# Re-staging of the routing steps in the fused program's tail, and a separate gate-row semaphore in the experts pipeline

A Trainium2 kernel in raw Bass, reviewed for correctness before it was run.

## The reference

~~~python
import numpy as np
import jax
import jax.numpy as jnp
def _softmax(x, axis=-1):
    return jax.nn.softmax(x, axis=axis)
def _gelu(x):
    return jax.nn.gelu(x, approximate=True)
def _silu(x):
    return jax.nn.silu(x)
def _sigmoid(x):
    return jax.nn.sigmoid(x)
def _layernorm(x, axis=-1, eps=1e-05):
    m = jnp.mean(x, axis=axis, keepdims=True)
    v = jnp.var(x, axis=axis, keepdims=True)
    return (x - m) / jnp.sqrt(v + eps)
def _scatter_add(tgt, idx, src, axis=0):
    return tgt.at[idx].add(src)
def _segment_sum(src, seg, n):
    return jax.ops.segment_sum(src, seg, n)
kernel_name = 'mk_adaln_d1_jaxref_r4_be863a'
def setup_inputs(seed: int=0):
    np.random.seed(seed)
    _w = jnp.asarray
    def _L0_attn_setup():
        import jax, jax.numpy as jnp
        import numpy as np
        HIDDEN = 256
        D_INNER = 512
        DT_RANK = 64
        STATE = 16
        KCONV = 4
        def _selective_scan(u, delta, A, B, C):
            deltaA = jnp.exp(delta[..., None] * A)
            dBu = (delta * u)[..., None] * B[:, :, None, :]
            deltaA_t = jnp.moveaxis(deltaA, 1, 0)
            dBu_t = jnp.moveaxis(dBu, 1, 0)
            C_t = jnp.moveaxis(C, 1, 0)
            def step(h, inp):
                dA_i, dBu_i, C_i = inp
                h = dA_i * h + dBu_i
                y = jnp.einsum('bdn,bn->bd', h, C_i)
                return (h, y)
            h0 = jnp.zeros(u.shape[:1] + u.shape[2:] + (A.shape[1],), dtype=u.dtype)
            _, ys = jax.lax.scan(step, h0, (deltaA_t, dBu_t, C_t))
            return jnp.moveaxis(ys, 0, 1)
        key = jax.random.key(seed)
        ks = jax.random.split(key, 9)
        s = lambda k, shape, sc=0.02: jax.random.normal(k, shape, dtype=jnp.float32) * sc
        return {'x': jax.random.normal(ks[0], (2, 256, HIDDEN), dtype=jnp.float32), 'in_proj_w': s(ks[1], (2 * D_INNER, HIDDEN)), 'conv_w': s(ks[2], (D_INNER, 1, KCONV), 0.2), 'conv_b': s(ks[3], (D_INNER,), 0.1), 'x_proj_w': s(ks[4], (DT_RANK + 2 * STATE, D_INNER)), 'dt_proj_w': s(ks[5], (D_INNER, DT_RANK), 0.1), 'dt_proj_b': s(ks[6], (D_INNER,), 0.1), 'A_log': s(ks[7], (D_INNER, STATE), 0.5), 'out_proj_w': s(ks[8], (HIDDEN, D_INNER))}
    _L0_attn_in = _L0_attn_setup()
    def _L0_ffn_setup():
        import jax, jax.numpy as jnp
        from jax import lax
        import numpy as np
        D = 256
        N = 8
        K = 2
        KS = 1
        H = 2 * D
        B, S = (2, 256)
        def _moe(x_BSD, Wg_DN, Wl1_ND2H, Wl2_NHD):
            b, s, d = x_BSD.shape
            x_MD = x_BSD.reshape(b * s, d)
            Nr = N - KS
            s_raw_MN = x_MD @ Wg_DN
            routed = jax.nn.softmax(s_raw_MN[:, :Nr].astype(jnp.float32), axis=-1)
            shared = jax.nn.softmax(s_raw_MN[:, Nr:].astype(jnp.float32), axis=-1)
            _, idx_MK = lax.top_k(routed, K - KS)
            mask = jnp.sum(jax.nn.one_hot(idx_MK, Nr, dtype=jnp.float32), axis=1)
            sel = routed * mask
            routed_n = sel / jnp.sum(sel, axis=-1, keepdims=True)
            shared_n = shared / jnp.sum(shared, axis=-1, keepdims=True)
            gates_MN = jnp.concatenate([routed_n, shared_n], axis=-1).astype(x_MD.dtype)
            def step(y_MD, inp):
                w1_D2H, w2_HD, g_M = inp
                z = x_MD @ w1_D2H
                a, bgate = jnp.split(z, 2, axis=-1)
                h = jax.nn.silu(bgate) * a
                return (y_MD + g_M[:, None] * (h @ w2_HD), None)
            y0 = jnp.zeros_like(x_MD)
            y_MD, _ = lax.scan(step, y0, (Wl1_ND2H, Wl2_NHD, gates_MN.T))
            return y_MD.reshape(b, s, d)
        key = jax.random.key(seed)
        k1, k2, k3, k4 = jax.random.split(key, 4)
        scale = 1.0 / np.sqrt(D).astype(np.float32)
        x = jax.random.normal(k1, (B, S, D), dtype=jnp.float32)
        Wg = jax.random.normal(k2, (D, N), dtype=jnp.float32) * scale
        Wl1 = jax.random.normal(k3, (N, D, 2 * H), dtype=jnp.float32) * scale
        Wl2 = jax.random.normal(k4, (N, H, D), dtype=jnp.float32) * scale
        return {'x_BSD': x, 'Wg_DN': Wg, 'Wl1_ND2H': Wl1, 'Wl2_NHD': Wl2}
    _L0_ffn_in = _L0_ffn_setup()
    _L0_c = _w((lambda *s: np.random.randn(*s).astype(np.float32) * 0.05)(4, 256))
    _L0_wmod = _w((lambda *s: np.random.randn(*s).astype(np.float32) * 0.05)(256, 6 * 256) * 256 ** (-0.5))
    _d = {'L0_attn_x': _L0_attn_in['x'], 'L0_attn_in_proj_w': _L0_attn_in['in_proj_w'], 'L0_attn_conv_w': _L0_attn_in['conv_w'], 'L0_attn_conv_b': _L0_attn_in['conv_b'], 'L0_attn_x_proj_w': _L0_attn_in['x_proj_w'], 'L0_attn_dt_proj_w': _L0_attn_in['dt_proj_w'], 'L0_attn_dt_proj_b': _L0_attn_in['dt_proj_b'], 'L0_attn_A_log': _L0_attn_in['A_log'], 'L0_attn_out_proj_w': _L0_attn_in['out_proj_w'], 'L0_ffn_Wg_DN': _L0_ffn_in['Wg_DN'], 'L0_ffn_Wl1_ND2H': _L0_ffn_in['Wl1_ND2H'], 'L0_ffn_Wl2_NHD': _L0_ffn_in['Wl2_NHD'], 'L0_c': _L0_c, 'L0_wmod': _L0_wmod}
    _x0 = _d['L0_attn_x']
    _d['L0_attn_x'] = jax.random.normal(jax.random.fold_in(jax.random.key(seed), 1), (4, 2048, 256), dtype=_x0.dtype)
    del _x0
    return _d
def reference(L0_attn_x, L0_attn_in_proj_w, L0_attn_conv_w, L0_attn_conv_b, L0_attn_x_proj_w, L0_attn_dt_proj_w, L0_attn_dt_proj_b, L0_attn_A_log, L0_attn_out_proj_w, L0_ffn_Wg_DN, L0_ffn_Wl1_ND2H, L0_ffn_Wl2_NHD, L0_c, L0_wmod):
    def _L0_attn_ref(x, in_proj_w, conv_w, conv_b, x_proj_w, dt_proj_w, dt_proj_b, A_log, out_proj_w):
        import jax, jax.numpy as jnp
        import numpy as np
        HIDDEN = 256
        D_INNER = 512
        DT_RANK = 64
        STATE = 16
        KCONV = 4
        def _selective_scan(u, delta, A, B, C):
            deltaA = jnp.exp(delta[..., None] * A)
            dBu = (delta * u)[..., None] * B[:, :, None, :]
            deltaA_t = jnp.moveaxis(deltaA, 1, 0)
            dBu_t = jnp.moveaxis(dBu, 1, 0)
            C_t = jnp.moveaxis(C, 1, 0)
            def step(h, inp):
                dA_i, dBu_i, C_i = inp
                h = dA_i * h + dBu_i
                y = jnp.einsum('bdn,bn->bd', h, C_i)
                return (h, y)
            h0 = jnp.zeros(u.shape[:1] + u.shape[2:] + (A.shape[1],), dtype=u.dtype)
            _, ys = jax.lax.scan(step, h0, (deltaA_t, dBu_t, C_t))
            return jnp.moveaxis(ys, 0, 1)
        b, l, _ = x.shape
        xr = x @ in_proj_w.T
        xs, res = jnp.split(xr, 2, axis=-1)
        xc = jnp.moveaxis(xs, 1, 2)
        xc = jax.lax.conv_general_dilated(xc, conv_w, window_strides=(1,), padding=[(KCONV - 1, 0)], feature_group_count=D_INNER, dimension_numbers=('NCH', 'OIH', 'NCH'))
        xc = xc + conv_b[None, :, None]
        xs = jnp.moveaxis(xc, 2, 1)
        xs = jax.nn.silu(xs)
        x_dbl = xs @ x_proj_w.T
        dt, B, C = jnp.split(x_dbl, [DT_RANK, DT_RANK + STATE], axis=-1)
        delta = jax.nn.softplus(dt @ dt_proj_w.T + dt_proj_b)
        A = -jnp.exp(A_log.astype(jnp.float32))
        y = _selective_scan(xs, delta, A, B, C)
        y = y * jax.nn.silu(res)
        return y @ out_proj_w.T
    def _L0_ffn_ref(x_BSD, Wg_DN, Wl1_ND2H, Wl2_NHD):
        import jax, jax.numpy as jnp
        from jax import lax
        import numpy as np
        D = 256
        N = 8
        K = 2
        KS = 1
        H = 2 * D
        B, S = (2, 256)
        def _moe(x_BSD, Wg_DN, Wl1_ND2H, Wl2_NHD):
            b, s, d = x_BSD.shape
            x_MD = x_BSD.reshape(b * s, d)
            Nr = N - KS
            s_raw_MN = x_MD @ Wg_DN
            routed = jax.nn.softmax(s_raw_MN[:, :Nr].astype(jnp.float32), axis=-1)
            shared = jax.nn.softmax(s_raw_MN[:, Nr:].astype(jnp.float32), axis=-1)
            _, idx_MK = lax.top_k(routed, K - KS)
            mask = jnp.sum(jax.nn.one_hot(idx_MK, Nr, dtype=jnp.float32), axis=1)
            sel = routed * mask
            routed_n = sel / jnp.sum(sel, axis=-1, keepdims=True)
            shared_n = shared / jnp.sum(shared, axis=-1, keepdims=True)
            gates_MN = jnp.concatenate([routed_n, shared_n], axis=-1).astype(x_MD.dtype)
            def step(y_MD, inp):
                w1_D2H, w2_HD, g_M = inp
                z = x_MD @ w1_D2H
                a, bgate = jnp.split(z, 2, axis=-1)
                h = jax.nn.silu(bgate) * a
                return (y_MD + g_M[:, None] * (h @ w2_HD), None)
            y0 = jnp.zeros_like(x_MD)
            y_MD, _ = lax.scan(step, y0, (Wl1_ND2H, Wl2_NHD, gates_MN.T))
            return y_MD.reshape(b, s, d)
        return _moe(x_BSD, Wg_DN, Wl1_ND2H, Wl2_NHD)
    x = L0_attn_x
    mod = (_silu(L0_c) @ L0_wmod).reshape(L0_c.shape[0], 6, 1, -1)
    sa, ca, ga, sb, cb, gb = (mod[:, 0], mod[:, 1], mod[:, 2], mod[:, 3], mod[:, 4], mod[:, 5])
    ga = (2 * (ga >= 0) - 1) * jnp.maximum(jnp.abs(ga), 0.25)
    gb = (2 * (gb >= 0) - 1) * jnp.maximum(jnp.abs(gb), 0.25)
    h = _layernorm(x, axis=-1) * (1 + ca) + sa
    x = x + ga * _L0_attn_ref(h, L0_attn_in_proj_w, L0_attn_conv_w, L0_attn_conv_b, L0_attn_x_proj_w, L0_attn_dt_proj_w, L0_attn_dt_proj_b, L0_attn_A_log, L0_attn_out_proj_w)
    h = _layernorm(x, axis=-1) * (1 + cb) + sb
    x = x + gb * _L0_ffn_ref(h, L0_ffn_Wg_DN, L0_ffn_Wl1_ND2H, L0_ffn_Wl2_NHD)
    return x
_drawn_inputs = setup_inputs
def setup_inputs(seed=0):
    import zlib
    import numpy as np
    out = dict(_drawn_inputs(seed))
    spreads = {}
    factors = {}
    for name, (base, spread) in spreads.items():
        noise = np.random.default_rng([zlib.crc32(name.encode()), seed]).standard_normal(out[name].shape)
        drawn = base * np.exp(spread * noise) if base else spread * noise
        out[name] = jnp.asarray(drawn.astype(out[name].dtype))
    for name, factor in factors.items():
        out[name] = (out[name] * factor).astype(out[name].dtype)
    return out
~~~

## The kernel before

This version passed the check below.

Parts that the change does not touch are left out, as marked.

~~~python
import math
from contextlib import ExitStack
import concourse.bass as bass
from concourse import mybir
F32 = mybir.dt.float32
I32 = mybir.dt.int32
ALU = mybir.AluOpType
ACT = mybir.ActivationFunctionType
AX_X = mybir.AxisListType.X
P = 128
BATCH, SEQ, D = 4, 2048, 256
DI, DT_RANK, STATE, KCONV = 512, 64, 16, 4
NEXP, H = 8, 512
NR = NEXP - 1
T = 512
NCHUNK = BATCH * SEQ // T
CPB = SEQ // T
TT = T // P
KD = D // P
KI = DI // P
DS = 32
NSET = DI // DS
NF = P // DS
NG = STATE // NF
SPC = P // DS
RING = 8
ABANK = 3
NBANK = 3
EPS = 1e-5
BIG = 3.4028234e38
LINEAR = 40.0
NTILE = BATCH * SEQ // P
SLOT_TILES = NTILE + NR - 1
DT_ROWS = DT_RANK + 1
PROJ = DT_ROWS + 2 * STATE
SHARED_SETS = (2, 5, 7, 10, 13, 15)
UBUF = 2
OWN_SETS = tuple(s for s in range(NSET) if s not in SHARED_SETS)
EMPTY = 1 << 20
GR = 8
EARLY_TILES = NTILE - TT
EARLY_GROUPS = [range(g, min(g + GR, EARLY_TILES)) for g in range(0, EARLY_TILES, GR)]
PACK = BATCH * SEQ * 2
# ... lines 44 to 46 left out
class Room:
    def __init__(self, *parts):
        self.parts = [[part, 0] for part in parts]
    def take(self, shape, dt=F32):
# ... lines 51 to 70 left out
def fused_program(nc, ins, t, bc_dram, wout_dram, w2_dram, mod_dram, gb_dram, rows_dram, logits_dram):
# ... lines 72 to 74 left out
    with ExitStack() as ctx:
        sem = lambda n: ctx.enter_context(nc.semaphore(n))
        sb = lambda n, s: ctx.enter_context(nc.sbuf_tensor(n, s, F32))
        ps = lambda n, s: ctx.enter_context(nc.psum_tensor(n, s, F32))
# ... lines 79 to 147 left out
        N_OWN, N_SHARED = len(OWN_SETS), len(SHARED_SETS)
        SECOND = 0
# ... lines 150 to 220 left out
        FIRST_TRANSFERS = [("D", 0), ("D", 1), ("D", 2), ("U", 2), ("D", 3)]
        START = [("T", 0), ("T", 1), ("XS", 0), ("XS", 1), ("XS", 2), ("XS", 3), ("CV", 0), ("CV", 1), ("CV", 2), ("CV", 3), ("XP", 0),
                 ("DT", 0), ("DT", 1), ("DB", 0), ("DT", 2), ("DT", 3), ("DB", 1), ("RS", 0), ("DB", 2), ("RS", 1), ("DB", 3), ("RS", 2), ("RS", 3)]
        ACT_READS = ("T", "XS", "CV", "RS", "XP", "DT", "T2", "RB", "GL", "B")
# ... lines 225 to 230 left out
        FRONT = ("T", "XS", "CV", "RS", "XP", "DT", "DB")
# ... lines 232 to 239 left out
        VECTOR = ("SUM", "OP", "DB", "A", "Y")
# ... lines 241 to 274 left out
        def _(sp):
# ... lines 276 to 392 left out
            sp.dma_start(mod_dram.rearrange("w b d -> b w d"), rows[:, 0::3]).then_inc(mod_stored, 16)
            sp.dma_start(gb_dram, rows[:, 3]).then_inc(mod_stored, 16)
            hold(sp, bc_kept, 16, held)
            load_rep(b_rep, 0, 0, b_loaded)
# ... lines 397 to 424 left out
        def _(pe):
# ... lines 426 to 562 left out
            bodies(pe, body)
            def count(i):
                r = parts[i]
                pe.wait_ge(onehot, i + 1)
                if i == 0:
                    pe.wait_ge(consts, 11)
                nc.tensor.matmul(flat(r.total), ones, flat(r.one), start=True, stop=True).then_inc(counted, 1)
                nc.tensor.matmul(flat(r.prefix), below, flat(r.one), start=True, stop=True).then_inc(counted, 1)
            def place(g):
                pe.wait_ge(id_ready, g + 1)
                pe.wait_ge(lane_ready, g + 1)
                for n, j in enumerate(groups[g]):
                    last = nc.tensor.matmul(placed, at_lane[:, g % 2, n, :], sel[:, g % 2, n, :], start=(j == 0), stop=(j == NTILE - 1))
                last.then_inc(placed_made, 1)
            PLACES = {("OP", 0): [(count, 0)], ("GL", 0): [], ("B", 3): [(place, 0), (count, 1)], ("A", 0): [(place, 1)], ("A", 1): [(place, 2)],
                      ("A", 2): [(place, 3)], ("A", 3): [(place, 4), (place, 5)], ("Y", 0): [(place, 6), (place, 7)]}
            for c in (NCHUNK, NCHUNK + 1):
                for g, off in items:
                    if off < 0 and is_there(g, off, c):
                        group(g, off, c, c % 2)
                        if off == -1 and c == NCHUNK:
                            for step, n in PLACES.get(g, []):
                                step(n)
            pe.wait_ge(id_ready, len(groups))
            pe.wait_ge(lane_ready, len(groups))
            for n, j in enumerate(groups[-1]):
                last = nc.tensor.matmul(placed, at_lane[:, (len(groups) - 1) % 2, n, :], sel[:, (len(groups) - 1) % 2, n, :], start=False, stop=(j == NTILE - 1))
            last.then_inc(all_placed, 1)
        @block.scalar
        def _(act):
            zeros = t["w_x"][:, :, DT_RANK:DT_RANK + 1].to_broadcast([P, KI, KCONV - 1])
            def halo(f, m):
                act.wait_ge(conv_made, KI * f)
                nc.scalar.activation(xpad[:, :, 0:KCONV - 1], zeros if m == 0 else xpad[:, :, T:T + KCONV - 1], ACT.Copy).then_inc(halo_ready, 1)
            def group(g, f, m, first=False):
                kind, j = g
                half, b = m % 2, f // CPB
                second = known(f) and f == 1
                ps_ = read_bank(act, g, f)
                if kind == "T":
                    if j == 0:
                        act.wait_ge(turned, KD * (f + 1))
                    nc.scalar.activation(hT[:, j, :], ps_[:, :], ACT.Identity, scale=t["ca"][:, j, bass.ds(b, 1)],
                                         bias=t["sa"][:, j, bass.ds(b, 1)]).then_inc(hT_ready, 1)
                elif kind == "XS":
                    if j == 0 and not first:
                        act.wait_ge(halo_ready, f)
                    nc.scalar.activation(xpad[:, j, KCONV - 1:], ps_[:, :], ACT.Copy).then_inc(xs_ready, 1)
                elif kind == "RS":
                    if j == 0 and not first and not second:
                        act.wait_ge(out_made, 2 * (f - 1))
                    nc.scalar.activation(res[:, half, j, :], ps_[:, :], ACT.Copy).then_inc(res_pre, 1)
                elif kind == "CV":
                    if j == 0 and not first and not second:
                        act.wait_ge(u_made, N_OWN * (f - 1))
                        for i in range(UBUF):
                            act.wait_ge(urep_loaded[i], 16 * NF * (N_SHARED // UBUF) * (f - 1))
                    nc.scalar.activation(us[:, half, j, :], ps_[:, :], ACT.Identity, bias=t["cb"][:, j:j + 1]).then_inc(us_pre, 1)
                elif kind == "XP":
                    if not first:
                        act.wait_ge(db_made, KI * f)
                        act.wait_ge(bc_kept, 16 * f)
                    nc.scalar.activation(xdbl[:, :], ps_[0:PROJ, :], ACT.Identity, bias=t["ident"][0:PROJ, DT_RANK:DT_RANK + 1]).then_inc(xdbl_ready, 1)
                elif kind == "DT":
                    if not first:
                        for q in range(SPC):
                            act.wait_ge(drep_loaded[q], 16 * NF * (KI * (f - 1) + j + 1))
                        act.wait_ge(du_ready, 2 * (f - 1) + j // 2 + 1)
                    nc.scalar.activation(delta[:, j, :], ps_[:, :], ACT.Exp).then_inc(exp_ready, 1)
                elif kind == "T2":
                    if j == 0:
                        act.wait_ge(turned2, KD * (f + 1))
                    nc.scalar.activation(h2T[:, j, :], ps_[:, :], ACT.Identity, scale=t["cb2"][:, j, bass.ds(b, 1)],
                                         bias=t["sb2"][:, j, bass.ds(b, 1)]).then_inc(h2T_ready, 1)
                elif kind == "RB":
                    nc.scalar.activation(hid[:, 2 + j, :], ps_[:, :], ACT.Copy).then_inc(back_kept, 1)
# ... lines 639 to 683 left out
            def lump(kind, f, m):
# ... lines 685 to 700 left out
                elif kind == "HALO":
                    halo(f, m)
            def do(item, c, m):
                g, off = item
                f = c + off
# ... lines 706 to 719 left out
            def exps(c, s, m):
                q = s % SPC
                act.wait_ge(drep_loaded[q], 16 * NF * (KI * c + s // SPC + 1))
                for g in range(NG):
# ... lines 724 to 738 left out
                    if known(c) and c == 0 and s <= SECOND:
                        if u == NG * SECOND + NG - 1:
                            second_input()
                            for item in [item for n in range(SECOND + 1) for part in evict[n] for item in part]:
                                do(item, c, m)
                        continue
                    for item in evict[s][g]:
                        do(item, c, m)
            def second_input():
                halo(1, 1)
                normalize(1)
                for g, off in [item for s in range(NSET) for part in evict[s] for item in part]:
                    if off == 2 and g in early:
                        group(g, 1, 1)
# ... lines 753 to 764 left out
            for g in START:
# ... lines 766 to 771 left out
                if g[0] in ACT_READS:
                    group(g, 0, 0, first=True)
                if g[0] == "DT" and g[1] % 2:
                    logs(0, g[1] // 2)
            bodies(act, body)
            save(NCHUNK - 1, NSET - 1)
            def route_exp(i):
                act.wait_ge(shifted, i + 1)
                nc.scalar.activation(parts[i].ex, parts[i].ex, ACT.Exp).then_inc(exped, 1)
            route_exp(0)
            for item in [item for s in range(NSET) for part in evict[s] for item in part]:
                if item[1] == -1 or item[0][0] == "SRS":
                    do(item, NCHUNK, 0)
                    if item[0] == ("B", 1):
                        route_exp(1)
        @block.vector
        def _(dve):
            def layernorm(f):
                if known(f) and f == 1:
                    dve.wait_ge(stats_ready, 1)
                    dve.wait_ge(second_loaded, 16)
                else:
                    dve.wait_ge(x_loaded, 16 if known(f) and f == 0 else 16 * f)
                rows_in = n2 if known(f) and f == 1 else xin
                for tt in range(TT):
                    last = nc.vector.bn_stats(stats[:, tt, :], rows_in[:, tt, :])
# ... lines 798 to 872 left out
            def accumulate(f, j):
# ... lines 874 to 880 left out
                last.then_inc(acc_ready, 1)
            def do(item, c, m):
                (kind, j), off = item
                f = c + off
# ... lines 885 to 916 left out
            nc.vector.tensor_copy(t["sa"][:], cols_ps[:, 0:KD, :])
            nc.vector.tensor_scalar(t["ca"][:], cols_ps[:, KD:2 * KD, :], 1.0, None, ALU.add).then_inc(cols_kept, 1)
            dve.wait_ge(w_loaded, 4 * 16)
            for j in range(KI):
                for k in range(KCONV):
                    last = nc.vector.tensor_scalar(t["w_conv"][:, j, k, :], t["ident"][:], cw[:, j, k:k + 1], None, ALU.mult)
            last.then_inc(made_conv, 1)
            dve.wait_ge(a_exp, 1)
            nc.vector.tensor_scalar(t["a"][:], t["a"][:], -1.0, None, ALU.mult).then_inc(a_ready, 1)
            layernorm(1)
            dve.wait_ge(rows_made, 1)
            nc.vector.tensor_copy(rows[:, 0::3], rows_ps[:, 0::3, :]).then_inc(rows_step, 1)
            dve.wait_ge(rows_step, 1)
            nc.vector.tensor_scalar(sign, rows[:, 0::3], 0.0, None, ALU.is_ge).then_inc(cols_kept, 1)
            nc.vector.scalar_tensor_tensor(out=size, in0=rows[:, 0::3], scalar=-1.0, in1=rows[:, 0::3], op0=ALU.mult, op1=ALU.max).then_inc(rows_step, 1)
            dve.wait_ge(rows_step, 2)
# ... lines 933 to 936 left out
            nc.vector.tensor_copy(t["sb2"][:], cols2_ps[:, 0:KD, :])
            nc.vector.tensor_scalar(t["cb2"][:], cols2_ps[:, KD:2 * KD, :], 1.0, None, ALU.add).then_inc(cols_kept, 1)
            for h in range(2):
                for j in range(2 * h, 2 * h + 2):
# ... lines 941 to 948 left out
            v = nc.vector
            def soften(i):
                r = parts[i]
                if i == 0:
                    dve.wait_ge(early_loaded, 16)
                else:
                    dve.wait_ge(logits_kept, NCHUNK)
                link(v.tensor_reduce(r.mx, r.logits[:, :, 0:NR], AX_X, ALU.max))
                v.tensor_tensor(r.ex, r.logits[:, :, 0:NR], r.mx.unsqueeze(2).to_broadcast([P, r.n, NR]), ALU.subtract).then_inc(shifted, 1)
            def choose(i):
                r = parts[i]
                wide = lambda x: x.unsqueeze(2).to_broadcast([P, r.n, NR])
                dve.wait_ge(exped, i + 1)
                link(v.tensor_reduce(r.ss, r.ex, AX_X, ALU.add))
                link(v.reciprocal(r.rs, r.ss))
                link(v.tensor_tensor(r.pr, r.ex, wide(r.rs), ALU.mult))
                link(v.tensor_reduce(r.pm, r.pr, AX_X, ALU.max))
                link(v.tensor_tensor(r.mask, r.pr, wide(r.pm), ALU.is_ge))
                if i == 0:
                    dve.wait_ge(consts, 11)
                link(v.tensor_tensor_scan(flat(r.cum), flat(r.keep_e), flat(r.mask), 0.0, ALU.mult, ALU.add))
                v.scalar_tensor_tensor(out=r.one.rearrange("p e j -> p j e"), in0=r.cum, scalar=1.0, in1=r.mask, op0=ALU.is_equal, op1=ALU.mult).then_inc(onehot, 1)
            def weigh(i):
                r = parts[i]
                by_token = r.one.rearrange("p e j -> p j e")
                first = EARLY_TILES if i else 0
                dve.wait_ge(onehot, i + 1)
                link(v.tensor_tensor(r.work, r.pr, by_token, ALU.mult))
                link(v.tensor_reduce(r.ss, r.work, AX_X, ALU.add))
                link(v.reciprocal(r.rs, r.ss))
                link(v.tensor_tensor(r.value[:, :, 1], r.ss, r.rs, ALU.mult))
                link(v.tensor_tensor(r.work, by_token, pack.unsqueeze(1).to_broadcast([P, r.n, NR]), ALU.mult))
                link(v.tensor_reduce(r.pm, r.work, AX_X, ALU.add))
                link(v.tensor_tensor(r.value[:, :, 0], r.pm, id1[:, first:first + r.n], ALU.add))
            def allot(i):
                r = parts[i]
                n, w = r.n, r.w
                by_tile = lambda x: x.rearrange("p j e -> p e j")
                dve.wait_ge(counted, 2 * i + 1)
                dve.wait_ge(tri, 9)
                if i:
                    link(v.tensor_copy(r.tot[:, :, 0], parts[0].incl[:, :, EARLY_TILES]))
                    link(v.tensor_copy(r.hd[:, :, 0], parts[0].held[:, :, EARLY_TILES]))
                link(v.tensor_copy(r.tot[:, :, 1:w], r.total))
                link(v.tensor_tensor_scan(flat(r.incl), flat(r.keep_w), flat(r.tot), 0.0, ALU.mult, ALU.add))
                link(v.tensor_copy(r.ii, r.incl))
                link(v.tensor_scalar(r.ii, r.ii, -P, None, ALU.bitwise_and))
                link(v.tensor_copy(r.nt, r.ii))
                link(v.tensor_tensor(by_tile(r.new), r.nt[:, :, 1:w], r.nt[:, :, 0:n], ALU.subtract))
                link(v.tensor_tensor_scan(flat(r.alloc), ones_w[:, 0:n * NR], flat(r.new), flat(parts[0].alloc)[:, EARLY_TILES * NR - 1:EARLY_TILES * NR] if i else 0.0,
                                          ALU.mult, ALU.add))
                link(v.scalar_tensor_tensor(out=r.hd[:, :, 1:w], in0=by_tile(r.new), scalar=0.0, in1=by_tile(r.alloc), op0=ALU.is_gt, op1=ALU.mult))
                link(v.tensor_scalar(r.nn[:, :, 1:w], by_tile(r.new), 0.0, None, ALU.is_equal))
                link(v.tensor_tensor_scan(flat(r.held), flat(r.nn), flat(r.hd), 0.0, ALU.mult, ALU.add))
            def settle(i):
                r = parts[i]
                n, w = r.n, r.w
                fits, step_, at, more, by_token = (x.rearrange("p j e -> p (j e)").rearrange("p (e j) -> p e j", e=NR) for x in (r.ex, r.cum, r.mask, r.pr, r.work))
                link(v.tensor_tensor(fits, r.incl[:, :, 0:n], r.nt[:, :, 0:n], ALU.subtract))
                link(v.scalar_tensor_tensor(out=step_, in0=r.held[:, :, 1:w], scalar=float(-P), in1=r.held[:, :, 0:n], op0=ALU.add, op1=ALU.subtract))
                dve.wait_ge(counted, 2 * i + 2)
                link(v.tensor_tensor(at, r.prefix, fits, ALU.add))
# ... lines 1011 to 1015 left out
                link(v.tensor_copy(r.posi, r.slot))
                link(v.tensor_scalar(r.lanei, r.posi, P - 1, None, ALU.bitwise_and))
                link(v.tensor_scalar(r.posi, r.posi, P.bit_length() - 1, None, ALU.logical_shift_right))
                link(v.tensor_copy(r.tile, r.posi))
                v.tensor_copy(r.lane, r.lanei).then_inc(slots_known, 1)
            def spread_slots(g):
                r = parts[g // len(EARLY_GROUPS)]
                n = len(groups[g])
                first = groups[g].start - (EARLY_TILES if r is parts[1] else 0)
                spread = lambda x, m: x[:, first:first + n].unsqueeze(2).to_broadcast([P, n, m])
                among = lambda x, m: x.unsqueeze(1).to_broadcast([P, n, m])
                dve.wait_ge(slots_known, 1 + g // len(EARLY_GROUPS))
                if g >= 2:
                    dve.wait_ge(placed_made, g - 1)
                v.tensor_tensor(at_tile[:, g % 2, 0:n], among(kidx, SLOT_TILES), spread(r.tile, SLOT_TILES), ALU.is_equal).then_inc(at_ready, 1)
                v.tensor_tensor(at_lane[:, g % 2, 0:n], among(lanes, P), spread(r.lane, P), ALU.is_equal).then_inc(lane_ready, 1)
            FIRST, LAST = 0, 1
            ROUTED = {("Y", 1): [(choose, FIRST)], ("OP", 0): [(weigh, FIRST)], ("LN2", 0): [(allot, FIRST), (settle, FIRST), (spread_slots, 0), (soften, LAST), (spread_slots, 1),
                      (choose, LAST), (weigh, LAST), (allot, LAST), (settle, LAST)], ("A", 0): [(spread_slots, 2)], ("A", 1): [(spread_slots, 3)], ("A", 2): [(spread_slots, 4)],
                      ("A", 3): [(spread_slots, 5), (spread_slots, 6)], ("Y", 0): [(spread_slots, 7)]}
            soften(FIRST)
            for c in (NCHUNK, NCHUNK + 1):
                for item in [item for s in range(NSET) for part in vector[s] for item in part]:
                    if item[1] < 0:
                        do(item, c, c % CPB)
                        if c == NCHUNK:
                            for step, n in ROUTED.get(item[0], []):
                                step(n)
            spread_slots(len(groups) - 1)
            ids, gates = placed[:, 0:SLOT_TILES], placed[:, SLOT_TILES:]
            empty, idi = parts[0].tot.rearrange("p e j -> p (e j)")[:, 0:SLOT_TILES], parts[0].ii.rearrange("p e j -> p (e j)")[:, 0:SLOT_TILES]
            idf = parts[0].nt.rearrange("p e j -> p (e j)")[:, 0:SLOT_TILES]
            meta, owner = t["meta"], t["owner"]
            dve.wait_ge(all_placed, 1)
            link(v.tensor_copy(idi, ids))
            link(v.tensor_scalar(owner, idi, PACK.bit_length() - 1, None, ALU.logical_shift_right))
            link(v.tensor_scalar(idi, idi, PACK - 1, None, ALU.bitwise_and))
            link(v.tensor_copy(idf, idi))
            link(v.tensor_scalar(empty, idf, 0.5, float(EMPTY), ALU.is_lt, ALU.mult))
            link(v.scalar_tensor_tensor(out=meta[:, :, 2], in0=idf, scalar=-1.0, in1=empty, op0=ALU.add, op1=ALU.add))
            link(v.tensor_scalar(meta[:, :, 0], meta[:, :, 2], float(BATCH * SEQ - 1), None, ALU.min))
            link(v.tensor_copy(meta.bitcast(F32)[:, :, 3], gates))
            link(v.tensor_scalar(meta[:, :, 1], meta[:, :, 0], SEQ.bit_length() - 1, None, ALU.logical_shift_right))
        @block.gpsimd
        def _(pool):
            def rsqrt(f):
                hold(pool, stats_ready, f + 1, held)
                nc.gpsimd.tensor_scalar(mv[:, :, 1], mv[:, :, 1], EPS, None, ALU.add).then_inc(rstd_step, 1)
                nc.gpsimd.tensor_scalar(mv[:, :, 0], mv[:, :, 0], -1.0, None, ALU.mult).then_inc(rstd_step, 1)
                hold(pool, rstd_step, 3 * f + 2, held)
                nc.gpsimd.tensor_tensor(rstd[:], mv[:, :, 1], t["mhalf"][:, 0:TT], ALU.pow).then_inc(rstd_step, 1)
# ... lines 1067 to 1073 left out
            def rsqrt2(f):
                hold(pool, stats2_ready, f + 1, held)
                nc.gpsimd.tensor_scalar(mv2[:, :, 1], mv2[:, :, 1], EPS, None, ALU.add).then_inc(rstd2_step, 1)
                nc.gpsimd.tensor_scalar(mv2[:, :, 0], mv2[:, :, 0], -1.0, None, ALU.mult).then_inc(rstd2_step, 1)
                hold(pool, rstd2_step, 3 * f + 2, held)
                nc.gpsimd.tensor_tensor(rstd2[:], mv2[:, :, 1], t["mhalf"][:, 0:TT], ALU.pow).then_inc(rstd2_step, 1)
# ... lines 1080 to 1096 left out
            def weigh_states(c, s, par):
# ... lines 1098 to 1100 left out
                nc.gpsimd.tensor_tensor(hs[:, s % RING, :, :], hs[:, s % RING, :, :],
                                        c_rep[:, par, :].rearrange("p (g t) -> p g t", g=NG), ALU.mult).then_inc(hc_ready, 1)
            def do(item, c, m):
                (kind, j), off = item
                f = c + off
# ... lines 1106 to 1130 left out
            for a in range(NF):
                nc.gpsimd.affine_select(out=t["gather"], in_=t["gather"], compare_op=ALU.not_equal, fill=1.0,
                                        base=-DS * a, pattern=[[-1, DS]], channel_multiplier=1).then_inc(selectors, 1)
                pool.wait_ge(selectors, 2 + a)
            def scale(out, raw, g, count, stored, rows_out):
                for b in range(BATCH):
                    nc.gpsimd.tensor_tensor(out[:, b], raw, g[:, b:b + 1, :].to_broadcast([P, KI, D]), ALU.mult).then_inc(scaled, 1)
                pool.wait_ge(scaled, count)
                nc.gpsimd.dma_start(rows_out.rearrange("b p k d -> p b k d"), out).then_inc(stored, 16)
            rsqrt(0)
# ... lines 1141 to 1151 left out
            def constants():
                iota = lambda x, n, step_, base=0, mult=0: nc.gpsimd.iota(x, pattern=[[step_, n]], base=base, channel_multiplier=mult,
                                                                          allow_small_or_imprecise_dtypes=True).then_inc(consts, 1)
                pool.wait_ge(scan_done, NG * NSET * NCHUNK)
# ... lines 1156 to 1170 left out
                iota(pack, NR, PACK)
                nc.gpsimd.memset(parts[0].tot[:, :, 0], float(P - 1)).then_inc(tri, 1)
                nc.gpsimd.memset(parts[0].hd[:, :, 0], 0.0).then_inc(tri, 1)
                for r in parts:
                    nc.gpsimd.memset(r.nn[:, :, 0], 0.0).then_inc(tri, 1)
            def weigh_slots(g):
                r = parts[g // len(EARLY_GROUPS)]
                n = len(groups[g])
                first = groups[g].start - (EARLY_TILES if r is parts[1] else 0)
                hold(pool, at_ready, g + 1, held)
                if g >= 2:
                    pool.wait_ge(placed_made, g - 1)
                nc.gpsimd.tensor_tensor(sel[:, g % 2, 0:n].rearrange("p n (w k) -> p n w k", w=2), at_tile[:, g % 2, 0:n].unsqueeze(2).to_broadcast([P, n, 2, SLOT_TILES]),
                                        r.value[:, first:first + n].unsqueeze(3).to_broadcast([P, n, 2, SLOT_TILES]), ALU.mult).then_inc(id_ready, 1)
            constants()
            for item in [item for s in range(NSET) for item in gps[s]]:
                if item[1] == -1:
                    do(item, NCHUNK, 0)
            for g in range(len(groups)):
                weigh_slots(g)
def experts_program(nc, t, rows_dram, gb_dram, out):
    NB, AHEAD = 6, 4
    with ExitStack() as ctx:
        sem = lambda n: ctx.enter_context(nc.semaphore(n))
        sb = lambda n, s, dt=F32: ctx.enter_context(nc.sbuf_tensor(n, s, dt))
        ps = lambda n, s: ctx.enter_context(nc.psum_tensor(n, s, F32))
        cur, rows, gbr = sb("cur", [P, NB, 4], I32), sb("rows_sb", [P, NB, 2 * D]), sb("gbr", [P, NB, D])
        outr = sb("outr", [P, NB, D])
        hT, sg, hid, hidT = sb("hT5", [P, 2, KD, P]), sb("sg5", [P, 2, H]), sb("hid5", [P, 2, H]), sb("hidT5", [P, 2, KI, P])
        z = ps("z5", [P, 2, 2, H])
        t_ps, ht_ps, y_ps = ps("t5_ps", [P, KD, P]), ps("ht5_ps", [P, KI, P]), ps("y5_ps", [P, D])
        held = sem("held5")
        cur_ready, fetched = sem("cur_ready"), [sem(f"fetched{i}") for i in range(NB)]
        turned, hT_ready, z_made, silu_ready = sem("turned5"), sem("hT5_ready"), sem("z5_made"), sem("silu5_ready")
        hid_ready, hid_turned, hidT_ready, y_made = sem("hid5_ready"), sem("hid5_turned"), sem("hidT5_ready"), sem("y5_made")
        y_used, out_ready, stored = sem("y5_used"), sem("out5_ready"), [sem(f"stored{i}") for i in range(NB)]
        block = ctx.enter_context(nc.Block())
        N = SLOT_TILES
        first = lambda k, n: isinstance(k, int) and k < n
        def tile_at(k, d):
            if isinstance(k, int):
                return k + d, (k + d) % NB, (k + d) // NB
            return k + d, (2 + d) % NB, (k - 2) // NB + (2 + d) // NB
        def bodies(eng, body, straight=(SLOT_TILES - 2) % NB):
            for k in range(2):
                body(lambda d: tile_at(k, d))
            with eng.Fori(2, N - straight - NB + 1, NB) as k:
                for i in range(NB):
                    body(lambda d: tile_at(k, i + d))
            for k in range(N - straight, N):
                body(lambda d: tile_at(k, d))
        is_last = lambda k, n: isinstance(k, int) and k >= N - n
        @block.gpsimd
        def _(pool):
            def fetch(k, q, n):
                if not first(k, NB):
                    pool.wait_ge(stored[q], 16 * n)
                nc.gpsimd.tensor_copy(cur[:, q, :], t["meta"][:, k, :]).then_inc(cur_ready, 1)
                hold(pool, cur_ready, k + 1, held)
                nc.gpsimd.indirect_dma_start(rows[:, q, :], None, rows_dram, bass.IndirectOffsetOnAxis(cur[:, q, 0:1], 0)).then_inc(fetched[q], 16)
                nc.gpsimd.indirect_dma_start(gbr[:, q, :], None, gb_dram, bass.IndirectOffsetOnAxis(cur[:, q, 1:2], 0)).then_inc(fetched[q], 16)
            def store(k, q, n):
                hold(pool, out_ready, k + 1, held)
                nc.gpsimd.indirect_dma_start(out, bass.IndirectOffsetOnAxis(cur[:, q, 2:3], 0), outr[:, q, :], None,
                                             bounds_check=BATCH * SEQ - 1, oob_is_err=False).then_inc(stored[q], 16)
            def body(at):
                if not first(at(0)[0], 1):
                    store(*at(-1))
                if not is_last(at(0)[0], AHEAD):
                    fetch(*at(AHEAD))
            for k in range(AHEAD):
                fetch(*tile_at(k, 0))
            bodies(pool, body, straight=(N - 2) % NB + NB)
            store(*tile_at(N - 1, 0))
            for q in range(NB):
                pool.wait_ge(stored[q], 16 * ((N - 1 - q) // NB + 1))
        @block.tensor
        def _(pe):
            def turn(k, q, n):
                pe.wait_ge(fetched[q], 32 * n + 32)
                if not first(k, 1):
                    pe.wait_ge(hT_ready, k)
                for i in range(KD):
                    last = nc.tensor.transpose(t_ps[:, i, :], rows[:, q, i * P:(i + 1) * P], t["ident"][:])
                last.then_inc(turned, 1)
            def expert_in(k, q):
                e = pe.value_load(t["owner"][0:1, bass.ds(k, 1)], min_val=0, max_val=NR - 1)
                pe.wait_ge(hT_ready, k + 1)
                if not first(k, 2):
                    pe.wait_ge(hid_ready, k - 1)
                for half in range(2):
                    for i in range(KD):
# ... lines 1263 to 1265 left out
            def turn_hid(k, q):
                pe.wait_ge(hid_ready, k + 1)
                if not first(k, 1):
                    pe.wait_ge(hidT_ready, k)
                for i in range(KI):
                    last = nc.tensor.transpose(ht_ps[:, i, :], hid[:, q % 2, i * P:(i + 1) * P], t["ident"][:])
                last.then_inc(hid_turned, 1)
            def expert_out(k, q):
                e = pe.value_load(t["owner"][0:1, bass.ds(k, 1)], min_val=0, max_val=NR - 1)
                pe.wait_ge(hidT_ready, k + 1)
                if not first(k, 1):
                    pe.wait_ge(y_used, k)
                for i in range(KI):
                    last = nc.tensor.matmul(y_ps[:, :], hidT[:, q % 2, i, :], t["w2r"][:, e, i, :], start=(i == 0), stop=(i == KI - 1))
                last.then_inc(y_made, 1)
            def body(at):
                k, q, n = at(0)
                if not first(k, 2):
                    expert_out(*at(-2)[:2])
                if not is_last(k, 1):
                    turn(*at(1))
                if not first(k, 1):
                    turn_hid(*at(-1)[:2])
                expert_in(k, q)
            turn(0, 0, 0)
            bodies(pe, body)
            expert_out(N - 2, (N - 2) % NB)
            turn_hid(N - 1, (N - 1) % NB)
            expert_out(N - 1, (N - 1) % NB)
        @block.scalar
        def _(act):
            def keep_turned(k, q):
                act.wait_ge(turned, k + 1)
                if not first(k, 2):
                    act.wait_ge(z_made, k - 1)
                nc.scalar.activation(hT[:, q % 2], t_ps[:], ACT.Copy).then_inc(hT_ready, 1)
            def keep_hid(k, q):
                act.wait_ge(hid_turned, k + 1)
                if not first(k, 2):
                    act.wait_ge(y_made, k - 1)
                nc.scalar.activation(hidT[:, q % 2], ht_ps[:], ACT.Copy).then_inc(hidT_ready, 1)
            def body(at):
                k, q, n = at(0)
                if not first(k, 1):
                    keep_hid(*at(-1)[:2])
                if not is_last(k, 1):
                    keep_turned(k + 1, (q + 1) % NB)
                act.wait_ge(z_made, k + 1)
                if not first(k, 2):
                    act.wait_ge(hid_ready, k - 1)
                nc.scalar.activation(sg[:, q % 2, :], z[:, q % 2, 1, :], ACT.Silu).then_inc(silu_ready, 1)
            keep_turned(0, 0)
            bodies(act, body)
            keep_hid(N - 1, (N - 1) % NB)
        @block.vector
        def _(dve):
            def combine(k, q, n):
                dve.wait_ge(y_made, k + 1)
                dve.wait_ge(fetched[q], 32 * n + 32)
                nc.vector.scalar_tensor_tensor(out=outr[:, q, :], in0=y_ps[:, :], scalar=cur[:, q, 3:4].bitcast(F32), in1=gbr[:, q, :],
                                               op0=ALU.mult, op1=ALU.mult).then_inc(y_used, 1)
                dve.wait_ge(y_used, k + 1)
                nc.vector.tensor_tensor(outr[:, q, :], outr[:, q, :], rows[:, q, D:2 * D], ALU.add).then_inc(out_ready, 1)
            def body(at):
                k, q, n = at(0)
                dve.wait_ge(silu_ready, k + 1)
                if not first(k, 2):
                    dve.wait_ge(hid_turned, k - 1)
                nc.vector.tensor_tensor(hid[:, q % 2, :], z[:, q % 2, 0, :], sg[:, q % 2, :], ALU.mult).then_inc(hid_ready, 1)
                if not first(k, 1):
                    combine(*at(-1))
            bodies(dve, body)
            combine(*tile_at(N - 1, 0))
def build(nc, ins, out):
    dram = lambda n, s: nc.dram_tensor(n, s, F32, kind="Internal").ap()
    mod_dram, gb_dram, rows_dram = dram("mod_rows", [2, BATCH, D]), dram("gb_rows", [BATCH, D]), dram("token_rows", [BATCH * SEQ, 2 * D])
    bc_dram, logits_dram = dram("bc_rows", [2 * STATE, T]), dram("logit_rows", [BATCH * SEQ, NEXP])
    wout_dram, w2_dram = dram("w_out_rows", [BATCH, P, KI, D]), dram("w2_rows", [BATCH, P, KI, D])
    with ExitStack() as ctx:
        sb = lambda n, s: ctx.enter_context(nc.sbuf_tensor(n, s, F32))
# ... lines 1346 to 1353 left out
        with ExitStack() as inner:
            sb = lambda n, s: inner.enter_context(nc.sbuf_tensor(n, s, F32))
            spread = sb("spread", [P, NF, DS])
            t = keep | {
# ... lines 1358 to 1363 left out
                "w1s": sb("w1s", [P, KD, 2 * H]), "w2s": sb("w2s", [P, KI, D]), "wg": sb("wg", [P, KD, NEXP])}
            fused_program(nc, ins, t, bc_dram, wout_dram, w2_dram, mod_dram, gb_dram, rows_dram, logits_dram)
        experts_program(nc, keep, rows_dram, gb_dram, out)
def laid_out(x):
    import numpy as np
    a = {k: np.asarray(v) for k, v in x.items()}
    c = np.ascontiguousarray
    return {
# ... lines 1372 to 1374 left out
        "w_x": c(np.insert(a["L0_attn_x_proj_w"].T, DT_RANK, 0.0, axis=1)),
        "w_dt": c(np.concatenate([a["L0_attn_dt_proj_w"].T, a["L0_attn_dt_proj_b"][None]])),
        "a_cols": c(a["L0_attn_A_log"].reshape(KI, SPC, DS, NF, NG).transpose(3, 2, 0, 1, 4).reshape(P, NSET * NG)),
        "w_out": c(a["L0_attn_out_proj_w"].T), "wg": c(a["L0_ffn_Wg_DN"]), "w1": c(a["L0_ffn_Wl1_ND2H"]), "w2": c(a["L0_ffn_Wl2_NHD"]),
        "c": c(a["L0_c"].reshape(BATCH, KD, P).transpose(2, 1, 0)), "wmod": c(a["L0_wmod"]),
    }
def kernel(**inputs):
# ... lines 1382 to 1385 left out
    ins = {k[3:]: nc.dram_tensor(k, v.shape, mybir.dt.from_np(v.dtype), kind="ExternalInput").ap() for k, v in arrays.items()}
    out = nc.dram_tensor("out", [BATCH * SEQ, D], F32, kind="ExternalOutput").ap()
# ... lines 1388 to 1391 left out
~~~

## The change

The change shortens the tail in which tokens are routed to expert slots. It cuts `choose` and `allot` into smaller steps (`pick`, `hand_out`) and moves the counting matmuls, the second routing exponential and the slot placement, so that VectorE, TensorE and ScalarE wait less on each other. The weight computation of the early part moves off the path that leads to the first slots. In the experts program the gate rows get their own semaphores, so that the transposes wait only for the token rows, and the first expert matmul is issued before the second transpose.

~~~diff
--- before.py
+++ after.py
@@ -573,17 +573,18 @@
                 pe.wait_ge(lane_ready, g + 1)
                 for n, j in enumerate(groups[g]):
                     last = nc.tensor.matmul(placed, at_lane[:, g % 2, n, :], sel[:, g % 2, n, :], start=(j == 0), stop=(j == NTILE - 1))
                 last.then_inc(placed_made, 1)
-            PLACES = {("OP", 0): [(count, 0)], ("GL", 0): [], ("B", 3): [(place, 0), (count, 1)], ("A", 0): [(place, 1)], ("A", 1): [(place, 2)],
-                      ("A", 2): [(place, 3)], ("A", 3): [(place, 4), (place, 5)], ("Y", 0): [(place, 6), (place, 7)]}
+            PLACES = {("OP", 0): [(count, 0)], ("B", 2): [(count, 1)], ("A", 0): [(place, 0), (place, 1)], ("A", 1): [(place, 2)],
+                      ("A", 2): [(place, 3)], ("A", 3): [(place, 4)], ("Y", 0): [(place, 5), (place, 6)]}
             for c in (NCHUNK, NCHUNK + 1):
                 for g, off in items:
                     if off < 0 and is_there(g, off, c):
                         group(g, off, c, c % 2)
                         if off == -1 and c == NCHUNK:
                             for step, n in PLACES.get(g, []):
                                 step(n)
+            place(7)
             pe.wait_ge(id_ready, len(groups))
             pe.wait_ge(lane_ready, len(groups))
             for n, j in enumerate(groups[-1]):
                 last = nc.tensor.matmul(placed, at_lane[:, (len(groups) - 1) % 2, n, :], sel[:, (len(groups) - 1) % 2, n, :], start=False, stop=(j == NTILE - 1))
@@ -781,9 +782,9 @@
             route_exp(0)
             for item in [item for s in range(NSET) for part in evict[s] for item in part]:
                 if item[1] == -1 or item[0][0] == "SRS":
                     do(item, NCHUNK, 0)
-                    if item[0] == ("B", 1):
+                    if item[0] == ("B", 0):
                         route_exp(1)
         @block.vector
         def _(dve):
             def layernorm(f):
@@ -963,8 +964,10 @@
                 link(v.reciprocal(r.rs, r.ss))
                 link(v.tensor_tensor(r.pr, r.ex, wide(r.rs), ALU.mult))
                 link(v.tensor_reduce(r.pm, r.pr, AX_X, ALU.max))
                 link(v.tensor_tensor(r.mask, r.pr, wide(r.pm), ALU.is_ge))
+            def pick(i):
+                r = parts[i]
                 if i == 0:
                     dve.wait_ge(consts, 11)
                 link(v.tensor_tensor_scan(flat(r.cum), flat(r.keep_e), flat(r.mask), 0.0, ALU.mult, ALU.add))
                 v.scalar_tensor_tensor(out=r.one.rearrange("p e j -> p j e"), in0=r.cum, scalar=1.0, in1=r.mask, op0=ALU.is_equal, op1=ALU.mult).then_inc(onehot, 1)
@@ -994,8 +997,12 @@
                 link(v.tensor_copy(r.ii, r.incl))
                 link(v.tensor_scalar(r.ii, r.ii, -P, None, ALU.bitwise_and))
                 link(v.tensor_copy(r.nt, r.ii))
                 link(v.tensor_tensor(by_tile(r.new), r.nt[:, :, 1:w], r.nt[:, :, 0:n], ALU.subtract))
+            def hand_out(i):
+                r = parts[i]
+                n, w = r.n, r.w
+                by_tile = lambda x: x.rearrange("p j e -> p e j")
                 link(v.tensor_tensor_scan(flat(r.alloc), ones_w[:, 0:n * NR], flat(r.new), flat(parts[0].alloc)[:, EARLY_TILES * NR - 1:EARLY_TILES * NR] if i else 0.0,
                                           ALU.mult, ALU.add))
                 link(v.scalar_tensor_tensor(out=r.hd[:, :, 1:w], in0=by_tile(r.new), scalar=0.0, in1=by_tile(r.alloc), op0=ALU.is_gt, op1=ALU.mult))
                 link(v.tensor_scalar(r.nn[:, :, 1:w], by_tile(r.new), 0.0, None, ALU.is_equal))
@@ -1029,11 +1036,12 @@
                     dve.wait_ge(placed_made, g - 1)
                 v.tensor_tensor(at_tile[:, g % 2, 0:n], among(kidx, SLOT_TILES), spread(r.tile, SLOT_TILES), ALU.is_equal).then_inc(at_ready, 1)
                 v.tensor_tensor(at_lane[:, g % 2, 0:n], among(lanes, P), spread(r.lane, P), ALU.is_equal).then_inc(lane_ready, 1)
             FIRST, LAST = 0, 1
-            ROUTED = {("Y", 1): [(choose, FIRST)], ("OP", 0): [(weigh, FIRST)], ("LN2", 0): [(allot, FIRST), (settle, FIRST), (spread_slots, 0), (soften, LAST), (spread_slots, 1),
-                      (choose, LAST), (weigh, LAST), (allot, LAST), (settle, LAST)], ("A", 0): [(spread_slots, 2)], ("A", 1): [(spread_slots, 3)], ("A", 2): [(spread_slots, 4)],
-                      ("A", 3): [(spread_slots, 5), (spread_slots, 6)], ("Y", 0): [(spread_slots, 7)]}
+            ROUTED = {("Y", 1): [(choose, FIRST)], ("SUM", 3): [(pick, FIRST)], ("OP", 0): [(allot, FIRST)],
+                      ("LN2", 0): [(hand_out, FIRST), (settle, FIRST), (weigh, FIRST), (spread_slots, 0), (soften, LAST), (spread_slots, 1),
+                                   (choose, LAST), (pick, LAST), (weigh, LAST), (allot, LAST), (hand_out, LAST), (settle, LAST)],
+                      ("A", 0): [(spread_slots, 2)], ("A", 1): [(spread_slots, 3)], ("A", 2): [(spread_slots, 4)], ("A", 3): [(spread_slots, 5), (spread_slots, 6)], ("Y", 0): [(spread_slots, 7)]}
             soften(FIRST)
             for c in (NCHUNK, NCHUNK + 1):
                 for item in [item for s in range(NSET) for part in vector[s] for item in part]:
                     if item[1] < 0:
@@ -1199,9 +1207,9 @@
         hT, sg, hid, hidT = sb("hT5", [P, 2, KD, P]), sb("sg5", [P, 2, H]), sb("hid5", [P, 2, H]), sb("hidT5", [P, 2, KI, P])
         z = ps("z5", [P, 2, 2, H])
         t_ps, ht_ps, y_ps = ps("t5_ps", [P, KD, P]), ps("ht5_ps", [P, KI, P]), ps("y5_ps", [P, D])
         held = sem("held5")
-        cur_ready, fetched = sem("cur_ready"), [sem(f"fetched{i}") for i in range(NB)]
+        cur_ready, fetched, gb_fetched = sem("cur_ready"), [sem(f"fetched{i}") for i in range(NB)], [sem(f"gb_fetched{i}") for i in range(NB)]
         turned, hT_ready, z_made, silu_ready = sem("turned5"), sem("hT5_ready"), sem("z5_made"), sem("silu5_ready")
         hid_ready, hid_turned, hidT_ready, y_made = sem("hid5_ready"), sem("hid5_turned"), sem("hidT5_ready"), sem("y5_made")
         y_used, out_ready, stored = sem("y5_used"), sem("out5_ready"), [sem(f"stored{i}") for i in range(NB)]
         block = ctx.enter_context(nc.Block())
@@ -1227,9 +1235,9 @@
                     pool.wait_ge(stored[q], 16 * n)
                 nc.gpsimd.tensor_copy(cur[:, q, :], t["meta"][:, k, :]).then_inc(cur_ready, 1)
                 hold(pool, cur_ready, k + 1, held)
                 nc.gpsimd.indirect_dma_start(rows[:, q, :], None, rows_dram, bass.IndirectOffsetOnAxis(cur[:, q, 0:1], 0)).then_inc(fetched[q], 16)
-                nc.gpsimd.indirect_dma_start(gbr[:, q, :], None, gb_dram, bass.IndirectOffsetOnAxis(cur[:, q, 1:2], 0)).then_inc(fetched[q], 16)
+                nc.gpsimd.indirect_dma_start(gbr[:, q, :], None, gb_dram, bass.IndirectOffsetOnAxis(cur[:, q, 1:2], 0)).then_inc(gb_fetched[q], 16)
             def store(k, q, n):
                 hold(pool, out_ready, k + 1, held)
                 nc.gpsimd.indirect_dma_start(out, bass.IndirectOffsetOnAxis(cur[:, q, 2:3], 0), outr[:, q, :], None,
                                              bounds_check=BATCH * SEQ - 1, oob_is_err=False).then_inc(stored[q], 16)
@@ -1246,9 +1254,9 @@
                 pool.wait_ge(stored[q], 16 * ((N - 1 - q) // NB + 1))
         @block.tensor
         def _(pe):
             def turn(k, q, n):
-                pe.wait_ge(fetched[q], 32 * n + 32)
+                pe.wait_ge(fetched[q], 16 * n + 16)
                 if not first(k, 1):
                     pe.wait_ge(hT_ready, k)
                 for i in range(KD):
                     last = nc.tensor.transpose(t_ps[:, i, :], rows[:, q, i * P:(i + 1) * P], t["ident"][:])
@@ -1281,13 +1289,15 @@
             def body(at):
                 k, q, n = at(0)
                 if not first(k, 2):
                     expert_out(*at(-2)[:2])
+                if first(k, 1):
+                    expert_in(k, q)
                 if not is_last(k, 1):
                     turn(*at(1))
                 if not first(k, 1):
                     turn_hid(*at(-1)[:2])
-                expert_in(k, q)
+                    expert_in(k, q)
             turn(0, 0, 0)
             bodies(pe, body)
             expert_out(N - 2, (N - 2) % NB)
             turn_hid(N - 1, (N - 1) % NB)
@@ -1320,9 +1330,10 @@
         @block.vector
         def _(dve):
             def combine(k, q, n):
                 dve.wait_ge(y_made, k + 1)
-                dve.wait_ge(fetched[q], 32 * n + 32)
+                dve.wait_ge(fetched[q], 16 * n + 16)
+                dve.wait_ge(gb_fetched[q], 16 * n + 16)
                 nc.vector.scalar_tensor_tensor(out=outr[:, q, :], in0=y_ps[:, :], scalar=cur[:, q, 3:4].bitcast(F32), in1=gbr[:, q, :],
                                                op0=ALU.mult, op1=ALU.mult).then_inc(y_used, 1)
                 dve.wait_ge(y_used, k + 1)
                 nc.vector.tensor_tensor(outr[:, q, :], outr[:, q, :], rows[:, q, D:2 * D], ALU.add).then_inc(out_ready, 1)
~~~

## The check

The check is the build for the chip, then a run in the instruction-level simulator with its race detector on. The run must end, and the outputs must be finite and agree with the reference within bounds. The ways it can end:

A. it passes
B. a data race: two accesses to the same memory (SBUF, PSUM or DRAM) that nothing orders, a PSUM bank conflict among them
C. a semaphore race: a wait that different increments can meet, or an increment or clear that is not ordered with a wait and can change what the wait sees
D. deadlock or hang: instructions wait on each other for ever, whether the build finds the cycle, the simulator stops, or the run times out
E. NaN or inf turns up in an output or on the way
F. wrong values: finite, but they differ from the reference by more than the check allows
G. a read of memory that was never written or still holds another tile's data, or an access out of bounds
H. the build refuses the kernel: no space, an operand or instruction that the hardware rules do not allow, or a check of the builder such as low-precision accumulation
I. the chip stops the program with an error

## The review, before the run

**Experts program, semaphores.** `fetched[q]` now rises by 16 per use, and `turn` waits for `16 * n + 16`. `combine` waits for that and for `gb_fetched[q]` at `16 * n + 16`. A slot is refilled only after `stored[q]` reaches `16 * n`. That store follows `out_ready`, which follows both waits in `combine`, so one transfer per semaphore is in flight and `gbr` and `cur` are not overwritten early. Safe.

**Experts program, TensorE order.** For k = 0 the order is `turn(0)`, `expert_in(0)`, `turn(1)`. ScalarE's `keep_turned(0)` needs only `turned` 1, and `keep_turned(1)` gets `turned` 2 after `expert_in(0)`. Other trips keep the old order, because `first(k, 1)` is false for them. Safe.

**Placement chain.** There are 60 early tiles in 8 groups, plus one last group of 4.
- `spread_slots(2)` needs `placed_made` 1, from `place(0)` at A0; groups 0 and 1 were spread in LN2.
- Spread 3 needs 2 and spread 4 needs 3 (`place(2)` at A1). Spread 5 needs 4 (A2), and spread 6 needs 5 (`place(4)` at A3).
- Spread 7 needs 6 (`place(5)` at Y0). Spread 8 needs 7 (`place(6)` at Y0).
- `place(7)` and the last group follow the loop. Each wait points to an earlier step, so there is no cycle. `start` still falls only on j = 0, and `stop` on j = 63.

**Counting.** `pick(FIRST)` at SUM 3 posts `onehot` 1. TensorE's `count(0)` after OP 0 posts `counted` 1 and 2, and `allot(FIRST)` follows VectorE's OP 0. `count(1)` at B2 needs `pick(LAST)`, which needs `exped` 2 from ScalarE after B0. That needs `soften(LAST)` and so `logits_kept`. This holds if GL comes before B0 on ScalarE and SUM 3 follows Y 1 on VectorE. The item tables are not shown, so some risk of a hang remains.

**Memory overlays.** `allot` now writes `incl`, `ii`, `nt` and `new` before LN2. If hidden `Room` regions overlap something still read there and nothing orders the two, it is a race. This cannot be closed from the text.

**Scratch reuse inside the routing part: the least trusted place.** `settle` takes its scratch from the routing tensors: `fits, step_, at, more, by_token = (... for x in (r.ex, r.cum, r.mask, r.pr, r.work))`. So `more` lies on `r.pr`, the softmax probabilities. Before the change `weigh` ran ahead of `settle` for both parts. Now LAST still has `weigh` first, but FIRST runs `(hand_out, FIRST), (settle, FIRST), (weigh, FIRST)`.

`weigh` begins with `v.tensor_tensor(r.work, r.pr, by_token, ALU.mult)`, so for the 60 early tiles it reads what `settle` left. All of this is on VectorE and linked, so it is ordered and no race is reported.

The writes of `more` are in hidden lines. Its name, `step_` and `at` suggest a flag that `at` has crossed 128, perhaps multiplied by the step. A tile brings about 18 tokens per expert, so a crossing happens in about one tile of seven and most entries are 0. The layout differs too: `settle` uses e·60 + j and `weigh` uses j·7 + e.

The one-hot picks one entry per token, so `r.ss` is 0 for many tokens. `v.reciprocal(r.rs, r.ss)` then gives inf, and `r.value[:, :, 1]` = 0 · inf = NaN. Any nonzero entry, even a wrong one, would give about 1, which is the correct top-1 gate. The fault therefore shows as NaN, not as a slightly wrong number.

The NaN spreads. `sel` is `at_tile` times `r.value`, and 0 · NaN is NaN across all slot columns of the gate half. The placement matmul sums over partitions, so gates of every slot become NaN. They reach `meta[:, :, 3]`, then `combine` and `out`. The id half survives, because `value[:, :, 0]` uses only `r.one`, `pack` and `id1`.

The forecast would fail only if the hidden lines leave nonzero values in `r.pr` wherever `weigh` samples it.

Chances: A 7%, B 8%, C 2%, D 5%, E 70%, F 5%, G 1%, H 1%, I 1%.

Forecast: E

## The result

The version produced NaN or inf.

~~~text
NonfiniteError: delta has 6913 nonfinite elements, 90.01302083333333%
~~~

## The repair

A later version passed the same check. Against the failing version:

~~~diff
--- before.py
+++ after.py
@@ -1004,19 +1004,19 @@
                 by_tile = lambda x: x.rearrange("p j e -> p e j")
                 link(v.tensor_tensor_scan(flat(r.alloc), ones_w[:, 0:n * NR], flat(r.new), flat(parts[0].alloc)[:, EARLY_TILES * NR - 1:EARLY_TILES * NR] if i else 0.0,
                                           ALU.mult, ALU.add))
                 link(v.scalar_tensor_tensor(out=r.hd[:, :, 1:w], in0=by_tile(r.new), scalar=0.0, in1=by_tile(r.alloc), op0=ALU.is_gt, op1=ALU.mult))
                 link(v.tensor_scalar(r.nn[:, :, 1:w], by_tile(r.new), 0.0, None, ALU.is_equal))
                 link(v.tensor_tensor_scan(flat(r.held), flat(r.nn), flat(r.hd), 0.0, ALU.mult, ALU.add))
             def settle(i):
                 r = parts[i]
                 n, w = r.n, r.w
-                fits, step_, at, more, by_token = (x.rearrange("p j e -> p (j e)").rearrange("p (e j) -> p e j", e=NR) for x in (r.ex, r.cum, r.mask, r.pr, r.work))
+                fits, step_, at, more, by_token = (x.rearrange("p j e -> p (j e)")[:, 0:n * NR].rearrange("p (e j) -> p e j", e=NR) for x in (r.ex, r.cum, r.mask, r.tot, r.work))
                 link(v.tensor_tensor(fits, r.incl[:, :, 0:n], r.nt[:, :, 0:n], ALU.subtract))
                 link(v.scalar_tensor_tensor(out=step_, in0=r.held[:, :, 1:w], scalar=float(-P), in1=r.held[:, :, 0:n], op0=ALU.add, op1=ALU.subtract))
                 dve.wait_ge(counted, 2 * i + 2)
                 link(v.tensor_tensor(at, r.prefix, fits, ALU.add))
                 link(v.scalar_tensor_tensor(out=more, in0=at, scalar=float(P - 1), in1=step_, op0=ALU.is_ge, op1=ALU.mult))
                 link(v.tensor_tensor(at, at, r.held[:, :, 0:n], ALU.add))
                 link(v.tensor_tensor(at, at, more, ALU.add))
                 link(v.scalar_tensor_tensor(out=by_token, in0=at, scalar=float(1 - P), in1=r.one, op0=ALU.add, op1=ALU.mult))
                 link(v.tensor_reduce(r.slot, by_token.rearrange("p e j -> p j e"), AX_X, ALU.add))
~~~

## Why

**The fault.** The change moves `weigh` behind `settle` for the early part: `("LN2", 0): [(hand_out, FIRST), (settle, FIRST), (weigh, FIRST), ...`. Before, `weigh` ran at `("OP", 0)` and `settle` later, at `("LN2", 0)`.

`settle` uses routing tensors as scratch, and its fourth view, `more`, lies on `r.pr`. The repair's context prints the write: `out=more, in0=at, scalar=float(P - 1), in1=step_, op0=ALU.is_ge, op1=ALU.mult`. After `settle(FIRST)`, `r.pr` no longer holds softmax probabilities. It holds `(at >= 127) * step_`.

**The arithmetic.** `more` is nonzero mainly where a tile has crossed into the expert's next slot tile and that slot tile does not follow the one before it (a slot tile that is exactly full also gives some nonzero entries). With 7680 early tokens spread roughly evenly over 7 experts, each expert has about 1100 tokens. That is 8 to 9 crossings in 60 tiles, each reaching about half of the partitions. The first tile adds to this, since `tot` starts at `P - 1`. Somewhat under one entry in ten is therefore nonzero.

`weigh` reads `r.pr` in the j·7 + e layout, while `more` was written as e·60 + j. The one-hot picks a single entry per token. Where that entry is 0, `r.ss` is 0, and `link(v.reciprocal(r.rs, r.ss))` gives inf. The next product, `r.ss` times `r.rs`, is 0 · inf = NaN.

**The message.** 6913 elements at 90.01302083333333% means 7680 in all, which is 128 partitions × 60 early tiles. That is the shape of `r.ss`, `r.rs` and `r.value[:, :, 1]` in part 0. About 10% of the tokens hit a nonzero entry, near the rough count above. The softplus `delta` is written at least 128 × 512 elements at a time, as in `delta[:, j, :]`, which does not fit. The name `delta` then most likely means that the routing scratch is carved from that buffer; the carving lines are left out.

**The repair.** Replacing `r.pr` by `r.tot` as the storage of `more` removes the fault. `r.pr` survives `settle`, so `weigh(FIRST)` reads probabilities again. `r.tot` is free by then: `allot` has consumed it in the scan into `r.incl`, and `weigh` does not read it. Part 1 takes `incl`, `held` and `alloc` from part 0, not `tot`. The later `empty` view of `parts[0].tot` is written afresh after all placement.

The slice `[:, 0:n * NR]` is needed because `r.tot` has w = n + 1 columns per expert, 427 elements against 420. On the other four tensors it changes nothing. This is a cure, since the value read is now the right one.

The splits into `pick` and `hand_out`, the new `PLACES`, the earlier `route_exp(1)`, the `gb_fetched` semaphores and the TensorE reorder have nothing to do with it. The repair leaves them all, and that version passed. Putting `weigh` before `settle` again for FIRST would also restore the read (not run in this version).

**Not settled.** Whether the tool objected to the reciprocal's inf or to the NaN of the product after it. Both have the same element count; in code order the reciprocal comes first.

## On a chip

By the code the harm is real: `weigh` reads overwritten probabilities on any machine, because these steps are linked one to the next on VectorE and run in this order. Nothing shown says what the chip's reciprocal gives for 0; inf leads to NaN gates, and any finite value leads to a gate of 0 where about 1 is right, so the output is wrong either way.

## The review in hindsight

The review was right in cause and letter. The deciding step was to read the scratch list of `settle`, see that "`more` lies on `r.pr`", and compare the order of `weigh` and `settle` for each part before and after the change. It then closed the question of E against F: a nonzero wrong entry cancels in `r.ss` times `r.rs`, while a zero entry does not.

The lines that write `more` were left out, and its guess at them, a flag times the step, is what the repair's context shows. Its estimate of mostly zero entries matches the 90% in the message.

One difference, not an error of reasoning: it followed the NaN through `sel`, the placement matmul and `meta` to `out`, and, though it named the reciprocal's inf, took NaN as the form in which the fault shows. The first nonfinite value in code order is the inf of `r.rs`, and the message's count of 7680 places the stop in the routing scratch of part 0, before any placement.

## What to carry to other kernels

When a step is moved within one engine's order, list every buffer that the steps it now follows use as scratch, and check that none of them is still to be read by the moved step. Where semaphore waits order each step after the one before, such a reuse is not a race, so a race detector has nothing to report. When a nonfinite count comes with a percentage, divide to get the total and match it to a tile's shape: the total can narrow down the instruction better than the buffer's name does.
